# A change to a kernel

A Trainium2 kernel in raw Bass. Each change is traced through the code before it is run; then its result is given, and at the end why.

## The inputs

From the reference program:

~~~python
kernel_name = 'mk_adj_resnorm_d4_adj_r2_8dc669'
~~~

The reference program's inputs, by name, type and shape:

~~~text
x: float32 [32, 256, 256]
adj: float32 [32, 256, 256]
nodemask: bool [32, 256]
L0_gnn_W: float32 [256, 512]
L1_gnn_W1: float32 [256, 256]
L1_gnn_b1: float32 [256]
L1_gnn_W2: float32 [256, 256]
L1_gnn_b2: float32 [256]
L1_gnn_W3: float32 [256, 256]
L1_gnn_b3: float32 [256]
L2_gnn_W_qkv: float32 [256, 1536]
L2_gnn_W_out: float32 [512, 256]
L2_gnn_b_out: float32 [256]
L3_gnn_W_qk: float32 [128, 256]
L3_gnn_W_v: float32 [256, 256]
~~~

## The kernel

This version passes the check below. Parts that the changes do not touch are left out, as marked.

~~~python
from contextlib import ExitStack
import numpy as np
import concourse.bass as bass
from concourse import mybir
F32 = mybir.dt.float32
F32R = mybir.dt.float32r
ALU = mybir.AluOpType
ACT = mybir.ActivationFunctionType
AX = mybir.AxisListType
def graph_blocks_kernel(nc, x, adj, nodemask, L0_W, L1_W1, L1_b1, L1_W2, L1_b2, L1_W3, L1_b3,
                        L2_Wqkv, L2_Wout, L2_bout, L3_Wqk, L3_Wv, out):
    G, N, F = x.shape
    P = 128
    NT = N // P
    FT = F // P
    D = 64
    HEADS = L2_Wout.shape[0] // D
    PAIRS = HEADS // 2
    INNER = HEADS * D
    LN_EPS, DEG_EPS = 1e-5, 1e-6
    MIX = 0.33
    QK_SCALE = D ** -0.5
    BIG = 2.0 ** 100
# ... lines 24 to 28 left out
    with ctx:
        def sb(name, shape, dt=F32):
            return ctx.enter_context(nc.sbuf_tensor(name, shape, dt))
        def sem(name):
            return ctx.enter_context(nc.semaphore(name))
        def sems(name, n=2):
            return [sem(f"{name}_{i}") for i in range(n)]
        w0_raw = sb("w0_raw", [P, F // P, 2 * F])
        w123_raw = sb("w123_raw", [P, 3, FT, F])
# ... lines 38 to 55 left out
        adj_sb = sb("adj_sb", [P, 2, NT, N])
        mask_u8 = sb("mask_u8", [1, 2, N], nodemask.dtype)
        mask_row = sb("mask_row", [1, N], F32R)
        mask2 = sb("mask2", [P, NT, N])
        exp_adj = sb("exp_adj", [P, NT, N])
# ... lines 61 to 96 left out
        gate_sum = sb("gate_sum", [1, 1])
        gate_rsum = sb("gate_rsum", [1, 1])
        gate_exp = sb("gate_exp", [1, N])
        gate_prob = sb("gate_prob", [1, N])
        gate_col = sb("gate_col", [P, NT])
        x4_pre = sb("x4_pre", [P, NT, F])
        y_sb = sb("y_sb", [P, 2, NT, F])
        bn = sb("bn", [P, 4, NT, 6])
        mv = sb("mv", [P, 4, NT, 2])
        rstd = sb("rstd", [P, 4, NT])
        bank_f = ctx.enter_context(nc.psum_tensor("bank_f", [P, 3, 512], F32))
        bank_d = ctx.enter_context(nc.psum_tensor("bank_d", [P, 2, 512], F32))
        bank_q = ctx.enter_context(nc.psum_tensor("bank_q", [P, 512], F32))
        bank_t = ctx.enter_context(nc.psum_tensor("bank_t", [P, 512], F32))
        bank_o = ctx.enter_context(nc.psum_tensor("bank_o", [P, 512], F32))
        def halves(ap):
            return ap.rearrange("p (a b) -> p a b", a=2)
        dma_weights, dma_biases = sem("dma_weights"), sem("dma_biases")
        dma_graph = sems("dma_graph")
        dma_out = sem("dma_out")
        pool_const, pool_ident, pool_mask_row, pool_adj_sum, pool_extra, pool_minus_big = (
            sem(n) for n in ("pool_const", "pool_ident", "pool_mask_row", "pool_adj_sum",
                             "pool_extra", "pool_minus_big"))
        pool_rstd = sems("pool_rstd", 4)
        pool_x1_b3, pool_x2_bout = sem("pool_x1_b3"), sem("pool_x2_bout")
        (pe_w, pe_mask2, pe_xT, pe_adjT, pe_proj0, pe_agg, pe_x1T, pe_gcn, pe_x2T, pe_v, pe_y, pe_x3T,
         pe_proj3, pe_adjk, pe_gate_row, pe_gate_col) = (
            sem(n) for n in ("pe_w", "pe_mask2", "pe_xT", "pe_adjT", "pe_proj0", "pe_agg", "pe_x1T", "pe_gcn",
                             "pe_x2T", "pe_v", "pe_y", "pe_x3T", "pe_proj3", "pe_adjk", "pe_gate_row",
                             "pe_gate_col"))
        pe_sup, pe_hid = sems("pe_sup", 3), sems("pe_hid")
        pe_qk, pe_pv = sems("pe_qk"), sems("pe_pv")
        pe_scores = [sems(f"pe_scores{i}_") for i in range(2)]
        pe_probT = [sems(f"pe_probT{i}_") for i in range(2)]
        (act_w, act_mask2, act_xT, act_adjT, act_deg, act_exp_adj, act_sup0, act_self, act_x1T, act_x2T, act_v,
         act_x3T, act_qkv3, act_gate_exp, act_gate_col) = (
            sem(n) for n in ("act_w", "act_mask2", "act_xT", "act_adjT", "act_deg", "act_exp_adj", "act_sup0", "act_self",
                             "act_x1T", "act_x2T", "act_v", "act_x3T", "act_qkv3", "act_gate_exp",
                             "act_gate_col"))
        act_sup, act_hid = sems("act_sup", 3), sems("act_hid")
        act_qk, act_exp, act_oT = sems("act_qk"), sems("act_exp"), sems("act_oT")
        act_probT = [sems(f"act_probT{i}_") for i in range(2)]
        (dve_w, dve_zero, dve_xT, dve_adjT, dve_deg, dve_rdeg, dve_sup0, dve_agg, dve_x1_pre, dve_x1, dve_x1T,
         dve_x2_pre, dve_x2, dve_x2T, dve_x3_pre, dve_x3, dve_x3T, dve_k3_hi, dve_k3, dve_gate, dve_gate_max,
         dve_gate_shift, dve_gate_rsum, dve_gate_prob, dve_x4_pre, dve_y) = (
            sem(n) for n in ("dve_w", "dve_zero", "dve_xT", "dve_adjT", "dve_deg", "dve_rdeg", "dve_sup0",
                             "dve_agg", "dve_x1_pre", "dve_x1", "dve_x1T", "dve_x2_pre", "dve_x2", "dve_x2T",
                             "dve_x3_pre", "dve_x3", "dve_x3T", "dve_k3_hi", "dve_k3", "dve_gate",
                             "dve_gate_max", "dve_gate_shift", "dve_gate_rsum", "dve_gate_prob", "dve_x4_pre",
                             "dve_y"))
        dve_sup, dve_hid_hi, dve_hid = sems("dve_sup", 3), sems("dve_hid_hi"), sems("dve_hid")
        dve_bn, dve_mv, dve_var = sems("dve_bn", 4), sems("dve_mv", 4), sems("dve_var", 4)
        dve_qk, dve_rsum, dve_oT = sems("dve_qk"), sems("dve_rsum"), sems("dve_oT")
        dve_scores = [sems(f"dve_scores{i}_") for i in range(2)]
        dve_prob = [sems(f"dve_prob{i}_") for i in range(2)]
        def reuse(eng, semaphore, n):
            if not isinstance(n, int) or n > 0:
                eng.wait_ge(semaphore, n)
        class Counts:
            def __init__(self, eng, s):
                keep = (lambda v: v) if isinstance(s, int) else eng.snap
                self.tail = keep(s) if not isinstance(s, int) else s
                self.att = keep(s + 1)
                self.front = keep(s + 2)
                self.two = [keep(2 * s), keep(2 * s + 1), keep(2 * s + 2)]
            def pair(self, p, back=0):
                return self.two[1 + p // 2 - back]
        def slots(eng, slot, last_step=None):
            slot(0, 0, tail=False, front=True)
            with eng.Fori(0, G // 2 - 1) as u:
                slot(2 * u + 1, 1, tail=True, front=True)
                slot(2 * u + 2, 0, tail=True, front=True)
            slot(G - 1, 1, tail=True, front=False)
        WEIGHT_DMAS, BIAS_DMAS = 8, 4
        TILES_W = 5
        block = ctx.enter_context(nc.Block())
        @block.sync
        def _(sp):
            def load(g, b):
                sp.dma_start(x_sb[:, b], x_d[bass.ds(g, 1)].rearrange("g p n f -> (g p) n f")) \
                    .then_inc(dma_graph[b], 16)
                sp.dma_start(adj_sb[:, b], adj_d[bass.ds(g, 1)].rearrange("g p n f -> (g p) n f")) \
                    .then_inc(dma_graph[b], 16)
                sp.dma_start(mask_u8[:, b], nodemask[bass.ds(g, 1)]).then_inc(dma_graph[b], 16)
            def store(g, b):
                sp.dma_start(out_d[bass.ds(g, 1)].rearrange("g p n f -> (g p) n f"), y_sb[:, b]) \
                    .then_inc(dma_out, 16)
            sp.sem_inc(dma_out, 32)
            load(0, 0)
            sp.dma_start(w0_raw[:, :, :], L0_W.rearrange("(n p) f -> p n f", p=P)).then_inc(dma_weights, 16)
            for i, w in enumerate((L1_W1, L1_W2, L1_W3)):
                sp.dma_start(w123_raw[:, i], w.rearrange("(k p) h -> p k h", p=P)).then_inc(dma_weights, 16)
            sp.dma_start(wqkv_raw[:, :, :], L2_Wqkv.rearrange("(k p) h -> p k h", p=P)).then_inc(dma_weights, 16)
            sp.dma_start(wout_raw[:, :, :], L2_Wout.rearrange("(k p) h -> p k h", p=P)).then_inc(dma_weights, 16)
            sp.dma_start(wqk3_raw[:, :], L3_Wqk).then_inc(dma_weights, 16)
            sp.dma_start(wv3_raw[:, :, :], L3_Wv.rearrange("(n p) f -> p n f", p=P)).then_inc(dma_weights, 16)
            sp.dma_start(b1_col[:, :], L1_b1.rearrange("(k p) -> p k", p=P), allow_slow_non_contiguous=True) \
                .then_inc(dma_biases, 16)
            sp.dma_start(b2_col[:, :], L1_b2.rearrange("(k p) -> p k", p=P), allow_slow_non_contiguous=True) \
                .then_inc(dma_biases, 16)
            sp.dma_start(b3_row[:, :], L1_b3.rearrange("(a f) -> a f", a=1).broadcast_to([P, F])) \
                .then_inc(dma_biases, 16)
            sp.dma_start(bout_row[:, :], L2_bout.rearrange("(a f) -> a f", a=1).broadcast_to([P, F])) \
                .then_inc(dma_biases, 16)
            load(1, 1)
            def slot(s, b, tail=True, prefetch=True):
                done = s + 1 if isinstance(s, int) else sp.snap(s + 1)
                if prefetch:
                    g = s + 2 if isinstance(s, int) else sp.snap(s + 2)
                    sp.wait_ge(pool_const, 1)
                    sp.wait_ge(dve_x1_pre, done)
                    sp.wait_ge(pe_adjT, done)
                    sp.wait_ge(pool_adj_sum, done)
                    sp.wait_ge(pool_mask_row, done)
                    load(g, b)
                if tail:
                    g = s - 1 if isinstance(s, int) else sp.snap(s - 1)
                    before = 16 * s + 16 if isinstance(s, int) else sp.snap(16 * s + 16)
                    sp.wait_ge(pool_const, 1)
                    sp.wait_ge(dve_y, s if isinstance(s, int) else sp.snap(s + 0))
                    sp.wait_ge(dma_out, before)
                    store(g, 1 - b)
            slot(0, 0, tail=False)
            with sp.Fori(0, G // 2 - 2) as u:
                slot(2 * u + 1, 1)
                slot(2 * u + 2, 0)
            slot(G - 3, 1)
            slot(G - 2, 0, prefetch=False)
            slot(G - 1, 1, prefetch=False)
            slot(G, 0, prefetch=False)
            sp.wait_ge(dma_out, 32 + 16 * G)
        @block.gpsimd
        def _(pool):
            def fixed_wait():
                pool.wait_ge(pool_const, 1)
            nc.gpsimd.memset(one[:, :], 1.0)
            nc.gpsimd.memset(minus_half[:, :], -0.5).then_inc(pool_const, 1)
            nc.gpsimd.memset(ident[:, :], 0.0).then_inc(pool_ident, 1)
            pool.wait_ge(pool_ident, 1)
            nc.gpsimd.affine_select(out=ident[:, :], in_=ident[:, :], compare_op=ALU.not_equal, fill=1.0,
                                    base=0, pattern=[[-1, P]], channel_multiplier=1).then_inc(pool_ident, 1)
            def front_inputs(n, b, loaded, before=0):
                fixed_wait()
                pool.wait_ge(dma_graph[b], loaded)
                reuse(pool, pe_mask2, before)
                nc.gpsimd.tensor_copy(mask_row[:, :], mask_u8[:, b]).then_inc(pool_mask_row, 1)
            def front_masks(n, b, before=0):
                pool.wait_ge(act_exp_adj, n)
                nc.gpsimd.tensor_tensor(exp_adj[:, :, :], exp_adj[:, :, :], adj_sb[:, b], ALU.add) \
                    .then_inc(pool_adj_sum, 1)
                pool.wait_ge(pool_adj_sum, n)
                pool.wait_ge(act_mask2, n)
                reuse(pool, dve_x3_pre, before)
                nc.gpsimd.tensor_tensor(extra[:, b], exp_adj[:, :, :], mask2[:, :, :], ALU.mult) \
                    .then_inc(pool_extra, 1)
                nc.gpsimd.tensor_scalar(minus_big[:, b], mask2[:, :, :], 1.0, BIG, ALU.subtract, ALU.mult) \
                    .then_inc(pool_minus_big, 1)
            def norm(k, n):
                pool.wait_ge(dve_var[k], n)
                nc.gpsimd.tensor_tensor(rstd[:, k], mv[:, k, :, 1], minus_half[:, :], ALU.pow) \
                    .then_inc(pool_rstd[k], 1)
            def add_row(src, row, dst, ready, done, n):
                pool.wait_ge(ready, n)
                last = nc.gpsimd.tensor_tensor(dst, src[:, :, :], row[:, :].unsqueeze(1).broadcast_to([P, NT, F]),
                                               ALU.add)
                last.then_inc(done, 1)
            def front(n, b, loaded):
                front_inputs(n, b, loaded)
                front_masks(n, b)
                norm(0, n)
                add_row(x1, b3_row, x1_b3[:, :, :], dve_x1, pool_x1_b3, n)
            pool.wait_ge(dma_biases, 16 * BIAS_DMAS)
            pool.wait_ge(pool_const, 1)
            front(1, 0, 48)
            norm(1, 1)
            add_row(x2, bout_row, x2_bout[:, 0], dve_x2, pool_x2_bout, 1)
            def slot(s, b, tail, front):
                c = Counts(pool, s)
                if front:
                    half = (s + 3) // 2 if isinstance(s, int) else None
                    loaded = 48 * half if half is not None else pool.snap(24 * (s + (3 if b else 2)))
                    front_inputs(c.front, 1 - b, loaded, c.att)
                    front_masks(c.front, 1 - b, c.tail)
                    norm(0, c.front)
                    add_row(x1, b3_row, x1_b3[:, :, :], dve_x1, pool_x1_b3, c.front)
                if tail:
                    norm(3, c.tail)
                norm(2, c.att)
                if front:
                    norm(1, c.front)
                    add_row(x2, bout_row, x2_bout[:, 1 - b], dve_x2, pool_x2_bout, c.front)
            slots(pool, slot)
            norm(3, G)
        @block.scalar
        def _(act):
            def copy(dst, src, scale=1.0):
                return nc.scalar.activation(dst, src, ACT.Copy, scale=scale)
            act.wait_ge(pe_w, 1)
            copy(w0[0][:, :, :], bank_f[:, 0:2, :]).then_inc(act_w, 1)
            act.wait_ge(pe_w, 2)
            copy(w3[0][:, :, :], bank_d[:, :, 0:L3C]).then_inc(act_w, 1)
            act.wait_ge(dma_weights, 16 * WEIGHT_DMAS)
            copy(w123[0][:, :, :, :], w123_raw[:, :, :, :]).then_inc(act_w, 1)
            for k in range(FT):
                last = copy(wqkv[0][:, k].rearrange("p i (h d) -> p i h d", d=D),
                            wqkv_raw[:, k].rearrange("p (h i d) -> p i h d", i=3, d=D))
            last.then_inc(act_w, 1)
            copy(wout[0][:, :, :], wout_raw[:, :, :]).then_inc(act_w, 1)
            act.wait_ge(dma_biases, 16 * BIAS_DMAS)
            def front_x(n, before=0):
                act.wait_ge(pe_mask2, n)
                reuse(act, pool_minus_big, before)
                copy(mask2[:, :, :], halves(bank_f[:, 0])).then_inc(act_mask2, 1)
                act.wait_ge(pe_xT, n)
                copy(fT[0][:, :, :], halves(bank_f[:, 1])).then_inc(act_xT, 1)
            def front_adj_t(n, b, before=0):
                act.wait_ge(pe_adjT, n)
                reuse(act, pe_adjk, before)
                copy(adjT[0][:, b], halves(bank_f[:, 2])).then_inc(act_adjT, 1)
            def front_from_adj(n, b, loaded, before=0):
                act.wait_ge(dma_graph[b], loaded)
                reuse(act, pool_extra, before)
                for t in range(NT):
                    last = nc.scalar.activation(adj_junk[:, t], adj_sb[:, b, t], ACT.Copy, accum_out=deg[:, t:t + 1])
                last.then_inc(act_deg, 1)
                nc.scalar.activation(exp_adj[:, :, :], adj_sb[:, b], ACT.Exp, scale=-1.0).then_inc(act_exp_adj, 1)
            def front_sup0(n):
                act.wait_ge(pe_proj0, n)
                copy(sup[0][:, :, :], bank_f[:, 0:2, F:2 * F]).then_inc(act_sup0, 1)
            def front_self(n):
                act.wait_ge(dve_sup0, n)
                copy(self_part[:, :, :], bank_f[:, 0:2, 0:F]).then_inc(act_self, 1)
            def hi(dst, bank, ready, n, done):
                act.wait_ge(ready, n)
                copy(dst, halves(bank)).then_inc(done, 1)
            def front_hidden(layer, n, bank, bias):
                act.wait_ge(pe_hid[layer], n)
                for h in range(FT):
                    last = nc.scalar.activation(hid[:, h], bank[:, h * N:(h + 1) * N], ACT.Relu,
                                                bias=bias[:, h:h + 1])
                last.then_inc(act_hid[layer], 1)
            def values(n):
                act.wait_ge(pe_v, n)
                copy(v_sb[:, :, :], bank_d[:, :, :], scale=MIX).then_inc(act_v, 1)
            def qk(p, c):
                act.wait_ge(pe_qk[p % 2], c.pair(p))
                copy(qT[0][:, p % 2], bank_q[:, 0:N])
                copy(kTz[0][0:D, p % 2, 0], bank_q[0:D, N:2 * N])
                copy(kTz[0][D:P, p % 2, 1], bank_q[D:P, N:2 * N]).then_inc(act_qk[p % 2], 1)
            def exps(p, c):
                for i in range(NT):
                    act.wait_ge(dve_scores[p % 2][i], c.pair(p))
                    for h in range(2):
                        last = nc.scalar.activation(prob[:, p % 2, i, h], prob[:, p % 2, i, h], ACT.Exp,
                                                    bias=shift[:, p % 2, h, i:i + 1], scale=-1.0,
                                                    accum_out=psum_exp[:, p % 2, h, i:i + 1])
                last.then_inc(act_exp[p % 2], 1)
            def probs_t(p, c):
                for h in range(2):
                    act.wait_ge(pe_probT[p % 2][h], c.pair(p))
                    reuse(act, pe_pv[p % 2], c.pair(p, 1))
                    copy(probT[:, p % 2, h], halves(bank_t[:, :])).then_inc(act_probT[p % 2][h], 1)
            def out_t(p, c):
                act.wait_ge(pe_pv[p % 2], c.pair(p))
                copy(oT[0][:, p], bank_o[:, 0:N]).then_inc(act_oT[p % 2], 1)
            def tail_qkv(n):
                act.wait_ge(pe_proj3, n)
                copy(qkv3[:, :, :], bank_d[:, :, 0:L3C]).then_inc(act_qkv3, 1)
            def tail_exp(n):
                act.wait_ge(dve_gate_shift, n)
                nc.scalar.activation(gate_exp[:, :], bank_o[0:1, 0:N], ACT.Exp, bias=gate_shift[:, :],
                                     accum_out=gate_sum[:, :]).then_inc(act_gate_exp, 1)
            def tail_col(n):
                act.wait_ge(pe_gate_col, n)
                copy(gate_col[:, :], bank_o[:, 0:NT]).then_inc(act_gate_col, 1)
            front_from_adj(1, 0, 48)
            front_x(1)
            front_adj_t(1, 0)
            front_sup0(1)
            front_self(1)
            hi(fT[0][:, :, :], bank_f[:, 0], pe_x1T, 1, act_x1T)
            hi(sup[0][:, :, :], bank_f[:, 1], pe_sup[0], 1, act_sup[0])
            front_hidden(0, 1, bank_f[:, 2], b1_col)
            hi(sup[0][:, :, :], bank_f[:, 0], pe_sup[1], 1, act_sup[1])
            front_hidden(1, 1, bank_f[:, 1], b2_col)
            hi(sup[0][:, :, :], bank_f[:, 2], pe_sup[2], 1, act_sup[2])
            hi(x2T[0][:, :, :], bank_f[:, 1], pe_x2T, 1, act_x2T)
            def slot(s, b, tail, front):
                c = Counts(act, s)
                values(c.att)
                qk(0, c)
                if tail:
                    hi(x3T[0][:, :, :], bank_o[:, :], pe_x3T, c.tail, act_x3T)
                if front:
                    front_x(c.front, c.att)
                if tail:
                    tail_qkv(c.tail)
                qk(1, c)
                if front:
                    half = (s + 3) // 2 if isinstance(s, int) else None
                    loaded = 48 * half if half is not None else act.snap(24 * (s + (3 if b else 2)))
                    front_from_adj(c.front, 1 - b, loaded, c.att)
                    front_adj_t(c.front, 1 - b, c.tail)
                exps(0, c)
                if front:
                    front_sup0(c.front)
                qk(2, c)
                if tail:
                    tail_exp(c.tail)
                if front:
                    front_self(c.front)
                exps(1, c)
                probs_t(0, c)
                qk(3, c)
                if tail:
                    tail_col(c.tail)
                out_t(0, c)
                exps(2, c)
                probs_t(1, c)
                if front:
                    hi(fT[0][:, :, :], bank_f[:, 0], pe_x1T, c.front, act_x1T)
                out_t(1, c)
                exps(3, c)
                if front:
                    hi(sup[0][:, :, :], bank_f[:, 1], pe_sup[0], c.front, act_sup[0])
                probs_t(2, c)
                if front:
                    front_hidden(0, c.front, bank_f[:, 2], b1_col)
                out_t(2, c)
                if front:
                    hi(sup[0][:, :, :], bank_f[:, 0], pe_sup[1], c.front, act_sup[1])
                probs_t(3, c)
                if front:
                    front_hidden(1, c.front, bank_f[:, 1], b2_col)
                out_t(3, c)
                if front:
                    hi(sup[0][:, :, :], bank_f[:, 2], pe_sup[2], c.front, act_sup[2])
                    act.wait_ge(pe_qk[1], c.pair(3))
                    hi(x2T[0][:, :, :], bank_f[:, 1], pe_x2T, c.front, act_x2T)
            slots(act, slot)
            hi(x3T[0][:, :, :], bank_o[:, :], pe_x3T, G, act_x3T)
            tail_qkv(G)
# ... lines 439 to 441 left out
        def _(dve):
            V = nc.vector
            def f32(ap):
                return ap.bitcast(F32)
            def lo(dst, src, hi_part):
                return V.tensor_tensor(dst, src, f32(hi_part), ALU.subtract)
            for part in range(2):
                V.memset(f32(kTz[part][D:P, :, 0]), 0.0)
                V.memset(f32(kTz[part][0:D, :, 1]), 0.0).then_inc(dve_zero, 1)
            dve.wait_ge(act_w, 1)
            lo(w0[1][:, :, :], bank_f[:, 0:2, :], w0[0][:, :, :]).then_inc(dve_w, 1)
            dve.wait_ge(act_w, 2)
            lo(w3[1][:, :, :], bank_d[:, :, 0:L3C], w3[0][:, :, :]).then_inc(dve_w, 1)
            dve.wait_ge(act_w, 3)
            lo(w123[1][:, :, :, :], w123_raw[:, :, :, :], w123[0][:, :, :, :]).then_inc(dve_w, 1)
            dve.wait_ge(act_w, 4)
            for k in range(FT):
                for i in range(3):
# ... lines 460 to 462 left out
            last.then_inc(dve_w, 1)
            dve.wait_ge(act_w, 5)
            lo(wout[1][:, :, :], wout_raw[:, :, :], wout[0][:, :, :]).then_inc(dve_w, 1)
            def split(parts, src, ready, n, done):
                dve.wait_ge(ready, n)
                lo(parts[1], src, parts[0]).then_inc(done, 1)
            def fixed_wait():
                dve.wait_ge(dve_zero, 2)
            def norm_stats(k, src, ready, n):
                dve.wait_ge(ready, n)
                for t in range(NT):
                    last = V.bn_stats(out=bn[:, k, t], in_=src[:, t])
                last.then_inc(dve_bn[k], 1)
                fixed_wait()
                dve.wait_ge(dve_bn[k], n)
                for t in range(NT):
                    last = V.bn_aggr(out=mv[:, k, t], in_=bn[:, k, t])
                last.then_inc(dve_mv[k], 1)
                dve.wait_ge(dve_mv[k], n)
                V.tensor_scalar(mv[:, k, :, 1], mv[:, k, :, 1], LN_EPS, None, ALU.add).then_inc(dve_var[k], 1)
            def norm_apply(k, src, dst, n, done):
                dve.wait_ge(pool_rstd[k], n)
                for t in range(NT):
                    last = V.tensor_scalar(dst[:, t], src[:, t], mv[:, k, t, 0:1], rstd[:, k, t:t + 1],
                                           ALU.subtract, ALU.mult)
                last.then_inc(done, 1)
            def front_x(n):
                split([a[:, :, :] for a in fT], halves(bank_f[:, 1]), act_xT, n, dve_xT)
            def front_adj_t(n, b):
                split([a[:, b] for a in adjT], halves(bank_f[:, 2]), act_adjT, n, dve_adjT)
            def front_degrees(n):
                dve.wait_ge(act_deg, n)
                V.tensor_scalar(rdeg[:, :], deg[:, :], DEG_EPS, None, ALU.max).then_inc(dve_deg, 1)
                dve.wait_ge(dve_deg, n)
                V.reciprocal(rdeg[:, :], rdeg[:, :]).then_inc(dve_rdeg, 1)
            def front_sup0(n):
                split([a[:, :, :] for a in sup], bank_f[:, 0:2, F:2 * F], act_sup0, n, dve_sup0)
            def front_agg(n, b):
                dve.wait_ge(pe_agg, n)
                dve.wait_ge(act_self, n)
                dve.wait_ge(dve_rdeg, n)
                for t in range(NT):
                    last = V.scalar_tensor_tensor(out=x1_pre[:, t], in0=bank_f[:, 2, t * F:(t + 1) * F],
                                                  scalar=rdeg[:, t:t + 1], in1=self_part[:, t],
                                                  op0=ALU.mult, op1=ALU.add)
                last.then_inc(dve_agg, 1)
                dve.wait_ge(dve_agg, n)
# ... lines 510 to 512 left out
            def front_hidden(layer, n):
                dve.wait_ge(act_hid[layer], n)
                V.tensor_copy(hidT[0][:, :, :], hid[:, :, :]).then_inc(dve_hid_hi[layer], 1)
                dve.wait_ge(dve_hid_hi[layer], n)
                lo(hidT[1][:, :, :], hid[:, :, :], hidT[0][:, :, :]).then_inc(dve_hid[layer], 1)
            def front_out(n):
                dve.wait_ge(pe_gcn, n)
                dve.wait_ge(pool_x1_b3, n)
                V.tensor_tensor(x2_pre[:, :, :], halves(bank_f[:, 0]), x1_b3[:, :, :], ALU.add) \
                    .then_inc(dve_x2_pre, 1)
                norm_stats(1, x2_pre, dve_x2_pre, n)
            def qk(p, c):
                dve.wait_ge(act_qk[p % 2], c.pair(p))
                lo(qT[1][:, p % 2], bank_q[:, 0:N], qT[0][:, p % 2])
                lo(kTz[1][0:D, p % 2, 0], bank_q[0:D, N:2 * N], kTz[0][0:D, p % 2, 0])
                lo(kTz[1][D:P, p % 2, 1], bank_q[D:P, N:2 * N], kTz[0][D:P, p % 2, 1]).then_inc(dve_qk[p % 2], 1)
            def scores(p, c, b):
                for i in range(NT):
                    fixed_wait()
                    dve.wait_ge(pe_scores[p % 2][i], c.pair(p))
                    if p == 0 and i == 0:
                        dve.wait_ge(pool_minus_big, c.att)
                    for h in range(2):
                        last = V.tensor_tensor_reduce(
                            out=prob[:, p % 2, i, h], in0=bank_d[:, i, h * N:(h + 1) * N],
                            in1=minus_big[:, b, i], scale=-QK_SCALE, scalar=3.0e38, op0=ALU.add, op1=ALU.min,
                            accum_out=shift[:, p % 2, h, i:i + 1])
                    last.then_inc(dve_scores[p % 2][i], 1)
            def probs(p, c, b):
                dve.wait_ge(act_exp[p % 2], c.pair(p))
                V.reciprocal(rsum[:, p % 2], psum_exp[:, p % 2]).then_inc(dve_rsum[p % 2], 1)
                dve.wait_ge(dve_rsum[p % 2], c.pair(p))
                for h in range(2):
                    for i in range(NT):
                        last = V.scalar_tensor_tensor(out=prob[:, p % 2, i, h], in0=prob[:, p % 2, i, h],
                                                      scalar=rsum[:, p % 2, h, i:i + 1], in1=extra[:, b, i],
                                                      op0=ALU.mult, op1=ALU.add)
                    last.then_inc(dve_prob[p % 2][h], 1)
            def out_t(p, c):
                dve.wait_ge(act_oT[p % 2], c.pair(p))
                lo(oT[1][:, p], bank_o[:, 0:N], oT[0][:, p]).then_inc(dve_oT[p % 2], 1)
            def attention_out(n, b):
                dve.wait_ge(pe_y, n)
                dve.wait_ge(pool_x2_bout, n)
                V.tensor_tensor(x3_pre[:, :, :], halves(bank_t[:, :]), x2_bout[:, b], ALU.add) \
                    .then_inc(dve_x3_pre, 1)
                norm_stats(2, x3_pre, dve_x3_pre, n)
            def tail_k(n):
                dve.wait_ge(act_qkv3, n)
                V.tensor_copy(k3[:, :, 0], qkv3[:, :, D:2 * D]).then_inc(dve_k3_hi, 1)
                dve.wait_ge(dve_k3_hi, n)
                lo(k3[:, :, 1], qkv3[:, :, D:2 * D], k3[:, :, 0]).then_inc(dve_k3, 1)
            def tail_gate(n):
                dve.wait_ge(pe_adjk, n)
                for t in range(NT):
                    last = V.tensor_tensor_reduce(
                        out=gate_junk[:, t], in0=bank_o[:, t * P:(t + 1) * P].rearrange("p (a d) -> p a d", a=2),
                        in1=qkv3[:, t, 0:D].unsqueeze(1).broadcast_to([P, 2, D]), scale=QK_SCALE, scalar=0.0,
                        op0=ALU.mult, op1=ALU.add, accum_out=gate[:, t:t + 1])
                last.then_inc(dve_gate, 1)
            def tail_max(n):
                dve.wait_ge(pe_gate_row, n)
                V.tensor_reduce(gate_max[:, :], bank_o[0:1, 0:N], AX.X, ALU.max).then_inc(dve_gate_max, 1)
                dve.wait_ge(dve_gate_max, n)
                V.tensor_scalar(gate_shift[:, :], gate_max[:, :], -1.0, None, ALU.mult).then_inc(dve_gate_shift, 1)
            def tail_prob(n):
                dve.wait_ge(act_gate_exp, n)
                V.reciprocal(gate_rsum[:, :], gate_sum[:, :]).then_inc(dve_gate_rsum, 1)
                dve.wait_ge(dve_gate_rsum, n)
                V.tensor_scalar(gate_prob[:, :], gate_exp[:, :], gate_rsum[:, :], None, ALU.mult) \
                    .then_inc(dve_gate_prob, 1)
            def tail_out(n):
                dve.wait_ge(act_gate_col, n)
                for t in range(NT):
                    last = V.scalar_tensor_tensor(out=x4_pre[:, t], in0=qkv3[:, t, 2 * D:L3C],
                                                  scalar=gate_col[:, t:t + 1], in1=x3[:, t],
                                                  op0=ALU.mult, op1=ALU.add)
                last.then_inc(dve_x4_pre, 1)
                norm_stats(3, x4_pre, dve_x4_pre, n)
            def tail_store(n, b, stored):
                dve.wait_ge(dma_out, stored)
                norm_apply(3, x4_pre, y_sb[:, b], n, dve_y)
            front_x(1)
            front_adj_t(1, 0)
            front_degrees(1)
            front_sup0(1)
            front_agg(1, 0)
            norm_apply(0, x1_pre, x1, 1, dve_x1)
            split([a[:, :, :] for a in fT], halves(bank_f[:, 0]), act_x1T, 1, dve_x1T)
            split([a[:, :, :] for a in sup], halves(bank_f[:, 1]), act_sup[0], 1, dve_sup[0])
            front_hidden(0, 1)
            split([a[:, :, :] for a in sup], halves(bank_f[:, 0]), act_sup[1], 1, dve_sup[1])
            front_hidden(1, 1)
            split([a[:, :, :] for a in sup], halves(bank_f[:, 2]), act_sup[2], 1, dve_sup[2])
            front_out(1)
            norm_apply(1, x2_pre, x2, 1, dve_x2)
            split([a[:, :, :] for a in x2T], halves(bank_f[:, 1]), act_x2T, 1, dve_x2T)
            def slot(s, b, tail, front):
                c = Counts(dve, s)
                qk(0, c)
                if tail:
                    split([a[:, :, :] for a in x3T], halves(bank_o[:, :]), act_x3T, c.tail, dve_x3T)
                if front:
                    front_x(c.front)
                if tail:
                    tail_k(c.tail)
                qk(1, c)
                if front:
                    front_degrees(c.front)
                    front_adj_t(c.front, 1 - b)
                scores(0, c, b)
                if tail:
                    tail_gate(c.tail)
                if front:
                    front_sup0(c.front)
                probs(0, c, b)
                qk(2, c)
                if tail:
                    tail_max(c.tail)
                scores(1, c, b)
# ... lines 633 to 644 left out
                if front:
                    split([a[:, :, :] for a in fT], halves(bank_f[:, 0]), act_x1T, c.front, dve_x1T)
                probs(2, c, b)
                out_t(1, c)
# ... lines 649 to 651 left out
                if tail:
                    tail_store(c.tail, 1 - b, 16 * s + 0 if isinstance(s, int) else dve.snap(16 * s))
                probs(3, c, b)
                if front:
# ... lines 656 to 661 left out
                if front:
                    split([a[:, :, :] for a in sup], halves(bank_f[:, 2]), act_sup[2], c.front, dve_sup[2])
                attention_out(c.att, b)
                if front:
                    front_out(c.front)
                norm_apply(2, x3_pre, x3, c.att, dve_x3)
                if front:
                    norm_apply(1, x2_pre, x2, c.front, dve_x2)
                    split([a[:, :, :] for a in x2T], halves(bank_f[:, 1]), act_x2T, c.front, dve_x2T)
            slots(dve, slot)
            split([a[:, :, :] for a in x3T], halves(bank_o[:, :]), act_x3T, G, dve_x3T)
# ... lines 673 to 679 left out
        def _(pe):
            mm = nc.tensor.matmul
            PASSES = ((0, 0), (0, 1), (1, 0))
            def product(dst, terms):
                count = len(terms) * len(PASSES)
                n = 0
                for left, right in terms:
                    for a, b in PASSES:
                        last = mm(dst, left[a], right[b], start=n == 0, stop=n == count - 1)
                        n += 1
                return last
            def cut(parts, *index):
                return [a[index] for a in parts]
            A = slice(None)
            def block_of(i, size=P):
                return slice(i * size, (i + 1) * size)
            def transpose_tiles(bank, src):
                for r in range(2):
                    for t in range(2):
                        last = nc.tensor.transpose(bank[:, r * N + t * P:r * N + (t + 1) * P],
                                                   src[:, t, block_of(r)], ident[:, :])
                return last
            pe.wait_ge(pool_ident, 2)
            pe.wait_ge(dma_weights, 16 * WEIGHT_DMAS)
            for k in range(FT):
                for part in range(2):
                    for o in range(FT):
                        last = nc.tensor.transpose(bank_f[:, k, part * F + o * P:part * F + (o + 1) * P],
                                                   w0_raw[:, o, part * F + k * P:part * F + (k + 1) * P],
                                                   ident[:, :])
            last.then_inc(pe_w, 1)
            for k in range(FT):
                nc.tensor.transpose(bank_d[:, k, 0:P], wqk3_raw[:, block_of(k)], ident[:, :])
                for o in range(FT):
                    last = nc.tensor.transpose(bank_d[:, k, P + o * P:P + (o + 1) * P],
                                               wv3_raw[:, o, block_of(k)], ident[:, :])
            last.then_inc(pe_w, 1)
            pe.wait_ge(dve_w, TILES_W)
            pe.wait_ge(dve_zero, 2)
            def front_transposes(n, b, loaded, before=0):
                pe.wait_ge(pool_mask_row, n)
                for t in range(NT):
                    last = mm(bank_f[:, 0, t * N:(t + 1) * N], mask_row[:, block_of(t)], mask_row[:, :],
                              start=True, stop=True)
                last.then_inc(pe_mask2, 1)
                pe.wait_ge(dma_graph[b], loaded)
                reuse(pe, dve_x2T, before)
                transpose_tiles(bank_f[:, 1], x_sb[:, b]).then_inc(pe_xT, 1)
                transpose_tiles(bank_f[:, 2], adj_sb[:, b]).then_inc(pe_adjT, 1)
            def front_project(n):
                pe.wait_ge(dve_xT, n)
                pe.wait_ge(act_mask2, n)
                for t in range(NT):
                    last = product(bank_f[:, t, :], [(cut(fT, A, k, block_of(t)), cut(w0, A, k)) for k in range(FT)])
                last.then_inc(pe_proj0, 1)
            def adj_times_support(bank, b):
                for t in range(NT):
                    last = product(bank[:, t * F:(t + 1) * F],
                                   [(cut(adjT, A, b, k, block_of(t)), cut(sup, A, k)) for k in range(NT)])
                return last
            def front_aggregate(n, b):
                pe.wait_ge(dve_sup0, n)
                pe.wait_ge(dve_adjT, n)
                adj_times_support(bank_f[:, 2], b).then_inc(pe_agg, 1)
            def front_x1_transpose(n):
                pe.wait_ge(dve_x1, n)
                transpose_tiles(bank_f[:, 0], x1).then_inc(pe_x1T, 1)
            def front_support(layer, n, bank, src, ready):
                pe.wait_ge(ready, n)
                for t in range(NT):
                    last = product(bank[:, t * F:(t + 1) * F],
                                   [(cut(src, A, k, block_of(t)), cut(w123, A, layer, k)) for k in range(FT)])
                last.then_inc(pe_sup[layer], 1)
            def front_hidden(layer, n, bank, b):
                pe.wait_ge(dve_sup[layer], n)
                for h in range(FT):
                    last = product(bank[:, h * N:(h + 1) * N],
                                   [(cut(sup, A, k, block_of(h)), cut(adjT, A, b, k)) for k in range(NT)])
                last.then_inc(pe_hid[layer], 1)
            def front_out(n, b):
                pe.wait_ge(dve_sup[2], n)
                adj_times_support(bank_f[:, 0], b).then_inc(pe_gcn, 1)
            def front_x2_transpose(n):
                pe.wait_ge(dve_x2, n)
                transpose_tiles(bank_f[:, 1], x2).then_inc(pe_x2T, 1)
            def values(n):
                pe.wait_ge(dve_x2T, n)
                for t in range(NT):
                    last = product(bank_d[:, t, :],
                                   [(cut(x2T, A, k, block_of(t)), cut(wqkv, A, k, 2)) for k in range(FT)])
                last.then_inc(pe_v, 1)
            def qk(p, c):
                reuse(pe, dve_qk[(p - 1) % 2], c.pair(p - 1) if p else c.two[0])
                for i in range(2):
                    last = product(bank_q[:, i * N:(i + 1) * N],
                                   [(cut(wqkv, A, k, i, block_of(p)), cut(x2T, A, k)) for k in range(FT)])
                last.then_inc(pe_qk[p % 2], 1)
            def scores(p, c):
                pe.wait_ge(dve_qk[p % 2], c.pair(p))
                for i in range(NT):
                    if p:
                        pe.wait_ge(dve_scores[(p - 1) % 2][i], c.pair(p - 1))
                    product(bank_d[:, i, :],
                            [(cut(qT, A, p % 2, block_of(i)),
                              [a[:, p % 2].rearrange("p h n -> p (h n)") for a in kTz])]) \
                        .then_inc(pe_scores[p % 2][i], 1)
            def probs_t(p, c, before):
                for h in range(2):
                    pe.wait_ge(dve_prob[p % 2][h], c.pair(p))
                    if h:
                        pe.wait_ge(act_probT[p % 2][0], c.pair(p))
                    elif p:
                        pe.wait_ge(act_probT[(p - 1) % 2][1], c.pair(p - 1))
                    else:
                        reuse(pe, dve_x3_pre, before)
                    transpose_tiles(bank_t[:, :], prob[:, p % 2, :, h]).then_inc(pe_probT[p % 2][h], 1)
            def attend(p, c, bank_free, free_at):
                pe.wait_ge(act_probT[p % 2][1], c.pair(p))
                if p == 0:
                    pe.wait_ge(act_v, c.att)
                reuse(pe, bank_free, free_at)
                for k in range(NT):
                    for h in range(2):
                        last = mm(bank_o[h * D:(h + 1) * D, 0:N], v_sb[:, k, (2 * p + h) * D:(2 * p + h + 1) * D],
                                  probT[:, p % 2, h, k], start=k == 0, stop=k == NT - 1)
                last.then_inc(pe_pv[p % 2], 1)
            def project_out(c):
                pe.wait_ge(dve_oT[0], c.pair(2))
                pe.wait_ge(dve_oT[1], c.pair(3))
                for t in range(NT):
                    last = product(bank_t[:, t * F:(t + 1) * F],
                                   [(cut(oT, A, p, block_of(t)), cut(wout, A, p)) for p in range(PAIRS)])
                last.then_inc(pe_y, 1)
            def tail_transpose(n):
                pe.wait_ge(dve_x3, n)
                transpose_tiles(bank_o[:, :], x3).then_inc(pe_x3T, 1)
            def tail_project(n, after_v):
                pe.wait_ge(dve_x3T, n)
                reuse(pe, act_v, after_v)
                for t in range(NT):
                    last = product(bank_d[:, t, 0:L3C],
                                   [(cut(x3T, A, k, block_of(t)), cut(w3, A, k)) for k in range(FT)])
                last.then_inc(pe_proj3, 1)
            def tail_adj_k(n, b):
                pe.wait_ge(dve_k3, n)
                for t in range(NT):
                    at = t * P
                    for k in range(NT):
                        mm(bank_o[:, at:at + 2 * D], adjT[0][:, b, k, block_of(t)],
                           k3[:, k].rearrange("p a d -> p (a d)"), start=k == 0, stop=False)
                    for k in range(NT):
                        last = mm(bank_o[:, at:at + D], adjT[1][:, b, k, block_of(t)], k3[:, k, 0],
                                  start=False, stop=k == NT - 1)
                last.then_inc(pe_adjk, 1)
            def tail_gate_row(n):
                pe.wait_ge(dve_gate, n)
                for t in range(NT):
                    last = nc.tensor.transpose(bank_o[0:1, t * P:(t + 1) * P], gate[:, t:t + 1], ident[:, :])
                last.then_inc(pe_gate_row, 1)
            def tail_gate_col(n):
                pe.wait_ge(dve_gate_prob, n)
                for t in range(NT):
                    last = mm(bank_o[:, t:t + 1], gate_prob[:, block_of(t)], one[:, :], start=True, stop=True)
                last.then_inc(pe_gate_col, 1)
# ... lines 844 to 854 left out
            def slot(s, b, tail, front):
                c = Counts(pe, s)
                values(c.att)
                qk(0, c)
                if tail:
                    tail_transpose(c.tail)
                if front:
                    half = (s + 3) // 2 if isinstance(s, int) else None
                    loaded = 48 * half if half is not None else pe.snap(24 * (s + (3 if b else 2)))
                    front_transposes(c.front, 1 - b, loaded, c.att)
                if tail:
                    tail_project(c.tail, c.att)
                qk(1, c)
                if tail:
                    tail_adj_k(c.tail, 1 - b)
                if tail:
                    pe.wait_ge(act_qkv3, c.tail)
                scores(0, c)
                if front:
                    front_project(c.front)
                qk(2, c)
                if tail:
                    tail_gate_row(c.tail)
                scores(1, c)
                probs_t(0, c, c.tail)
                if front:
                    front_aggregate(c.front, 1 - b)
                qk(3, c)
                if tail:
                    tail_gate_col(c.tail)
                    attend(0, c, act_gate_col, c.tail)
                else:
                    attend(0, c, act_v, 0)
                scores(2, c)
                probs_t(1, c, 0)
                if front:
                    front_x1_transpose(c.front)
                attend(1, c, dve_oT[0], c.pair(0))
                scores(3, c)
                if front:
                    front_support(0, c.front, bank_f[:, 1], fT, dve_x1T)
                probs_t(2, c, 0)
                if front:
                    front_hidden(0, c.front, bank_f[:, 2], 1 - b)
                attend(2, c, dve_oT[1], c.pair(1))
                if front:
                    front_support(1, c.front, bank_f[:, 0], hidT, dve_hid[0])
                probs_t(3, c, 0)
                if front:
                    front_hidden(1, c.front, bank_f[:, 1], 1 - b)
                attend(3, c, dve_oT[0], c.pair(2))
                if front:
                    front_support(2, c.front, bank_f[:, 2], hidT, dve_hid[1])
                project_out(c)
                if front:
                    front_out(c.front, 1 - b)
                    front_x2_transpose(c.front)
# ... lines 912 to 917 left out
_INS = ["x", "adj", "nodemask", "L0_gnn_W", "L1_gnn_W1", "L1_gnn_b1", "L1_gnn_W2", "L1_gnn_b2", "L1_gnn_W3",
        "L1_gnn_b3", "L2_gnn_W_qkv", "L2_gnn_W_out", "L2_gnn_b_out", "L3_gnn_W_qk", "L3_gnn_W_v"]
def kernel(**inputs):
# ... lines 921 to 926 left out
    for name in _INS:
        a = _np.ascontiguousarray(inputs[name])
        arrays[f"in_{name}"] = a
        args.append(nc.dram_tensor(f"in_{name}", a.shape, _mybir.dt.from_np(a.dtype), kind="ExternalInput").ap())
    args.append(nc.dram_tensor("out_0", inputs["x"].shape, F32, kind="ExternalOutput").ap())
# ... lines 932 to 935 left out
~~~

## The check

Each version is built for the chip and then run in the instruction-level simulator with its race detector on. The run must end, and the outputs must be finite and agree with the reference within bounds. A version can fail by a data race, a semaphore race, a deadlock, NaN or inf, wrong values, a read of memory that it has not written, or a refusal by the build. The simulator fills memory that was never written with NaN and refuses most reads of bytes that still belong to an earlier tile. The race detector takes semaphore waits and drains, with what follows from them, as order. Queue order serves between TensorE's matmuls and transposes, except in the row-tile case below; on another engine it does not order a compute instruction's write after an earlier compute instruction's read, whatever the distance. It also counts as data races, when nothing orders them, two engines on one PSUM bank and 32-partition quadrant, reads included; two matmuls from different row tiles of one tiling mode into one bank and quadrant; and two Pool instructions in which different Q7 cores both read or both write the same 16 partitions, the cores being counted from each operand's start partition. A wait on an engine's compute instruction covers its earlier compute instructions. Most reads of SBUF or PSUM bytes last written under another tensor's name are refused, padding included.

## Change 1, to the kernel above

~~~diff
--- before.py
+++ after.py
@@ -114,8 +114,8 @@
         dma_weights, dma_biases = sem("dma_weights"), sem("dma_biases")
         dma_graph = sems("dma_graph")
         dma_out = sem("dma_out")
-        pool_const, pool_ident, pool_mask_row, pool_adj_sum, pool_extra, pool_minus_big = (
-            sem(n) for n in ("pool_const", "pool_ident", "pool_mask_row", "pool_adj_sum",
+        pool_const, pool_ident, pool_adj_sum, pool_extra, pool_minus_big = (
+            sem(n) for n in ("pool_const", "pool_ident", "pool_adj_sum",
                              "pool_extra", "pool_minus_big"))
         pool_rstd = sems("pool_rstd", 4)
         pool_x1_b3, pool_x2_bout = sem("pool_x1_b3"), sem("pool_x2_bout")
@@ -128,9 +128,9 @@
         pe_qk, pe_pv = sems("pe_qk"), sems("pe_pv")
         pe_scores = [sems(f"pe_scores{i}_") for i in range(2)]
         pe_probT = [sems(f"pe_probT{i}_") for i in range(2)]
-        (act_w, act_mask2, act_xT, act_adjT, act_deg, act_exp_adj, act_sup0, act_self, act_x1T, act_x2T, act_v,
+        (act_w, act_mask_row, act_mask2, act_xT, act_adjT, act_deg, act_exp_adj, act_sup0, act_self, act_x1T, act_x2T, act_v,
          act_x3T, act_qkv3, act_gate_exp, act_gate_col) = (
-            sem(n) for n in ("act_w", "act_mask2", "act_xT", "act_adjT", "act_deg", "act_exp_adj", "act_sup0", "act_self",
+            sem(n) for n in ("act_w", "act_mask_row", "act_mask2", "act_xT", "act_adjT", "act_deg", "act_exp_adj", "act_sup0", "act_self",
                              "act_x1T", "act_x2T", "act_v", "act_x3T", "act_qkv3", "act_gate_exp",
                              "act_gate_col"))
         act_sup, act_hid = sems("act_sup", 3), sems("act_hid")
@@ -207,7 +207,7 @@
                     sp.wait_ge(dve_x1_pre, done)
                     sp.wait_ge(pe_adjT, done)
                     sp.wait_ge(pool_adj_sum, done)
-                    sp.wait_ge(pool_mask_row, done)
+                    sp.wait_ge(act_mask_row, done)
                     load(g, b)
                 if tail:
                     g = s - 1 if isinstance(s, int) else sp.snap(s - 1)
@@ -227,19 +227,12 @@
             sp.wait_ge(dma_out, 32 + 16 * G)
         @block.gpsimd
         def _(pool):
-            def fixed_wait():
-                pool.wait_ge(pool_const, 1)
             nc.gpsimd.memset(one[:, :], 1.0)
             nc.gpsimd.memset(minus_half[:, :], -0.5).then_inc(pool_const, 1)
             nc.gpsimd.memset(ident[:, :], 0.0).then_inc(pool_ident, 1)
             pool.wait_ge(pool_ident, 1)
             nc.gpsimd.affine_select(out=ident[:, :], in_=ident[:, :], compare_op=ALU.not_equal, fill=1.0,
                                     base=0, pattern=[[-1, P]], channel_multiplier=1).then_inc(pool_ident, 1)
-            def front_inputs(n, b, loaded, before=0):
-                fixed_wait()
-                pool.wait_ge(dma_graph[b], loaded)
-                reuse(pool, pe_mask2, before)
-                nc.gpsimd.tensor_copy(mask_row[:, :], mask_u8[:, b]).then_inc(pool_mask_row, 1)
             def front_masks(n, b, before=0):
                 pool.wait_ge(act_exp_adj, n)
                 nc.gpsimd.tensor_tensor(exp_adj[:, :, :], exp_adj[:, :, :], adj_sb[:, b], ALU.add) \
@@ -260,22 +253,18 @@
                 last = nc.gpsimd.tensor_tensor(dst, src[:, :, :], row[:, :].unsqueeze(1).broadcast_to([P, NT, F]),
                                                ALU.add)
                 last.then_inc(done, 1)
-            def front(n, b, loaded):
-                front_inputs(n, b, loaded)
+            def front(n, b):
                 front_masks(n, b)
                 norm(0, n)
                 add_row(x1, b3_row, x1_b3[:, :, :], dve_x1, pool_x1_b3, n)
             pool.wait_ge(dma_biases, 16 * BIAS_DMAS)
             pool.wait_ge(pool_const, 1)
-            front(1, 0, 48)
+            front(1, 0)
             norm(1, 1)
             add_row(x2, bout_row, x2_bout[:, 0], dve_x2, pool_x2_bout, 1)
             def slot(s, b, tail, front):
                 c = Counts(pool, s)
                 if front:
-                    half = (s + 3) // 2 if isinstance(s, int) else None
-                    loaded = 48 * half if half is not None else pool.snap(24 * (s + (3 if b else 2)))
-                    front_inputs(c.front, 1 - b, loaded, c.att)
                     front_masks(c.front, 1 - b, c.tail)
                     norm(0, c.front)
                     add_row(x1, b3_row, x1_b3[:, :, :], dve_x1, pool_x1_b3, c.front)
@@ -303,6 +292,10 @@
             last.then_inc(act_w, 1)
             copy(wout[0][:, :, :], wout_raw[:, :, :]).then_inc(act_w, 1)
             act.wait_ge(dma_biases, 16 * BIAS_DMAS)
+            def front_mask(n, b, loaded, before=0):
+                act.wait_ge(dma_graph[b], loaded)
+                reuse(act, pe_mask2, before)
+                copy(mask_row[:, :], mask_u8[:, b]).then_inc(act_mask_row, 1)
             def front_x(n, before=0):
                 act.wait_ge(pe_mask2, n)
                 reuse(act, pool_minus_big, before)
@@ -369,6 +362,7 @@
             def tail_col(n):
                 act.wait_ge(pe_gate_col, n)
                 copy(gate_col[:, :], bank_o[:, 0:NT]).then_inc(act_gate_col, 1)
+            front_mask(1, 0, 48)
             front_from_adj(1, 0, 48)
             front_x(1)
             front_adj_t(1, 0)
@@ -383,6 +377,10 @@
             hi(x2T[0][:, :, :], bank_f[:, 1], pe_x2T, 1, act_x2T)
             def slot(s, b, tail, front):
                 c = Counts(act, s)
+                if front:
+                    half = (s + 3) // 2 if isinstance(s, int) else None
+                    loaded = 48 * half if half is not None else act.snap(24 * (s + (3 if b else 2)))
+                    front_mask(c.front, 1 - b, loaded, c.att)
                 values(c.att)
                 qk(0, c)
                 if tail:
@@ -393,8 +391,6 @@
                     tail_qkv(c.tail)
                 qk(1, c)
                 if front:
-                    half = (s + 3) // 2 if isinstance(s, int) else None
-                    loaded = 48 * half if half is not None else act.snap(24 * (s + (3 if b else 2)))
                     front_from_adj(c.front, 1 - b, loaded, c.att)
                     front_adj_t(c.front, 1 - b, c.tail)
                 exps(0, c)
@@ -530,8 +526,6 @@
                 for i in range(NT):
                     fixed_wait()
                     dve.wait_ge(pe_scores[p % 2][i], c.pair(p))
-                    if p == 0 and i == 0:
-                        dve.wait_ge(pool_minus_big, c.att)
                     for h in range(2):
                         last = V.tensor_tensor_reduce(
                             out=prob[:, p % 2, i, h], in0=bank_d[:, i, h * N:(h + 1) * N],
@@ -609,6 +603,7 @@
             split([a[:, :, :] for a in x2T], halves(bank_f[:, 1]), act_x2T, 1, dve_x2T)
             def slot(s, b, tail, front):
                 c = Counts(dve, s)
+                dve.wait_ge(pool_minus_big, c.att)
                 qk(0, c)
                 if tail:
                     split([a[:, :, :] for a in x3T], halves(bank_o[:, :]), act_x3T, c.tail, dve_x3T)
@@ -717,7 +712,7 @@
             pe.wait_ge(dve_w, TILES_W)
             pe.wait_ge(dve_zero, 2)
             def front_transposes(n, b, loaded, before=0):
-                pe.wait_ge(pool_mask_row, n)
+                pe.wait_ge(act_mask_row, n)
                 for t in range(NT):
                     last = mm(bank_f[:, 0, t * N:(t + 1) * N], mask_row[:, block_of(t)], mask_row[:, :],
                               start=True, stop=True)
~~~

### Trace

1. The hunks, in order.
 - Names: `pool_mask_row` goes and `act_mask_row` comes, so the semaphore count is unchanged.
 - sync `slot`: the prefetch waits `act_mask_row` instead of `pool_mask_row`.
 - gpsimd: `fixed_wait` and `front_inputs` go (waits on `pool_const`, `dma_graph[b]`, `pe_mask2`; write of `mask_row`). `front` loses `loaded`, and the slot loses the `loaded` snap.
 - scalar: new `front_mask` (reads `mask_u8[:, b]`, writes `mask_row`). It is called in the prologue and at slot start, and the `loaded` computation moves there.
 - vector: `pool_minus_big >= c.att` moves from `scores(0)` to slot start.
 - tensor: `front_transposes` waits `act_mask_row`.

2. Operands of the new `copy(mask_row[:, :], mask_u8[:, b])`. Both are [1, N] in SBUF on partition 0. The Trainium skill gives ScalarE read and write access to SBUF and fp32 internal compute. ACT already writes F32R tiles such as `w0[0]`. A mask value of 0 or 1 converts exactly. The uint8 input as such is not listed for ScalarE by the skill, but the "any dtype" entry for its PSUM reads shows conversion on load. No objection follows from the rules.

3. Who writes `mask_u8` before the ACT read? The DMA of `load(g, b)`, 48 per load on `dma_graph[b]`.
 - Prologue: `front_mask(1, 0, 48)` needs all three DMAs of graph 0.
 - Slot 0, b=0: buffer 1, half = 3//2 = 1, value 48, graph 1's first load.
 - Slot 1, b=1: 24*(1+3) = 96 on buffer 0, graph 2, its second load.
 - Slot 2, b=0: 24*(2+2) = 96 on buffer 1, graph 3.
 - Slot G-2 is even with b=0: 24*G on buffer 1, where graph G-1 is load number G/2, and 48*G/2 = 24*G.
 - Slot G-1 has `front=False`.
 Every value is exact and complete.

4. Can the DMA overwrite `mask_u8` while ACT still reads it? In sync slot s, `load(s+2, b)` waits `act_mask_row >= s+1`. Count s+1 is graph s, held in buffer b. For s=0, graph 2 waits count 1, the prologue copy. The wait `sp.wait_ge(act_mask_row, done)` closes this.

5. `mask_row` write against earlier PE reads: `reuse(act, pe_mask2, before)` with before = c.att = s+1. Slot 0 waits 1 (prologue mask matmuls), slot 1 waits 2, slot G-2 waits G-1. Each count is the mask product of the preceding graph, whose last matmul carries the increment. The PE read waits `act_mask_row >= n`, n = s+2, raised by the copy itself. Both directions are held.

6. Does the earlier position on ACT form a cycle? ACT slot s now blocks before `values` and `qk(0)` until graph s+1 is loaded. Sync issues that load in its slot s-1, after `dve_x1_pre`, `pe_adjT`, `pool_adj_sum` and `act_mask_row` all reach s. Count s comes from slot s-2 fronts (for s=1, from the prologue). Ahead of it lies sync slot s-2's tail, waiting `dve_y >= s-2`, which DVE raises in slot s-2. None needs ACT slot s. For s=0 the load is `load(1, 1)`, issued unconditionally. `pe_mask2 >= s+1` comes from PE slot s-1. PE's next demand, `act_mask_row >= s+2`, is the first thing ACT does in the slot. No cycle.

7. Prologue cycle? ACT reaches `front_mask` after its five weight copies. These need `pe_w`, the weight DMAs and the biases. PE waits `dve_w >= 5`, which needs `act_w` 1 to 5, before waiting `act_mask_row`. ACT's copies do not wait for the fronts, so it ends.

8. What did Pool lose? Its `adj_sb` read had a direct `dma_graph` wait. Now it has `pool.wait_ge(act_exp_adj, n)`, and `front_from_adj(n)` on ACT waits the same `dma_graph[b]` at `loaded` before the Exp. Order follows transitively. The `pe_mask2` wait guarded only `mask_row`, which Pool no longer writes. `exp_adj` is ACT's and then Pool's, with `act_exp_adj` and `reuse(act, pool_extra, before)` both kept. `extra` and `minus_big` keep `reuse(pool, dve_x3_pre, before)`.

9. The removed in-loop `pool_const` wait: `minus_half` is read by `norm`. Before `front(1, 0)` the line `pool.wait_ge(pool_const, 1)` remains, and nothing decrements that semaphore in the printed lines. The constant is never rewritten.

10. What rode on the old Pool semaphore elsewhere? PE's wait on `pool_mask_row` also covered earlier Pool work.
 - PE reads of Pool data are `ident` and `one`. `pe.wait_ge(pool_ident, 2)` comes after both memsets on Pool.
 - Sync still waits `pool_adj_sum`, Pool's last read of `adj_sb`; `pe_adjT` covers the `x_sb` transposes before it.
 - ACT overwriting `mask2` still waits `pool_minus_big >= s+1`.
 - ACT overwriting `exp_adj` still waits `pool_extra >= s+1`.
 - DVE overwriting `x1` waits `pool_rstd[0]` at s+2, after Pool's `add_row` at s+1.
 None depended on the removed wait.

11. The DVE move: `pool_minus_big >= s+1` at slot start. Slot 0 needs 1, from Pool's prologue. A middle slot s needs Pool slot s-1's `front_masks(s+1)`, which waits `act_exp_adj`, `act_mask2` at s+1 and `dve_x3_pre >= s-1`, all before DVE slot s. Slot G-1 needs G, raised in Pool slot G-2. The wait is earlier than the reads of `minus_big` and `extra`, so coverage only grows. The threshold waits on one engine's increasing increments. No hang and no lost order.

12. Could a later load raise `dma_graph[b]` while a waiter on the older value is unordered? The waiters are ACT twice and PE once. The next load of that buffer follows `act_mask_row`, `pool_adj_sum` (after `act_exp_adj`) and `pe_adjT`, so all three have passed. Pool's removed wait leaves no waiter. `front_from_adj` reuses `loaded`, defined at slot start under the same `if front`.

13. Left-out lines: parts of `front_agg`, `slot` and `kernel` are not visible, and nothing is assumed about them.

14. Weighing: no printed access loses its order. The riskiest new access is ACT's read of `mask_u8` against the prefetch DMA, closed by `sp.wait_ge(act_mask_row, done)`. The riskiest new position is the ACT wait at slot start, which needs only work of earlier slots. The forecast is a clean run, with slight doubt over the dropped fixed wait.

Verdict before the run: it passes the check (chance of passing: 87 in 100).

### Result

The version passed the check.

## Why change 1 passed

A near version was refused by the build:

~~~text
AssertionError: tensor_tensor on nc.gpsimd: mult with in0 dt.uint8, in1 dt.uint8 and out dt.float32r has no Pool-engine datapath: with a floating-point out the Pool engine runs only pow, or add, subtract and mult on floating-point inputs (neuron-cc: NCC_IBIR766 "the Pool engine only supports pow/add/subtract/mult for float TensorTensor", or NCC_IXCG966 / NCC_IXCG083 when in0 is a 32- or 64-bit integer); use nc.vector.tensor_tensor
  line 228, in graph_blocks_kernel: @block.gpsimd
  line 268, in _: front(1, 0, 48)
  line 262, in front: front_inputs(n, b, loaded)
  line 239, in front_inputs: nc.gpsimd.tensor_tensor(mask_row[:, :], mask_u8[:, b], mask_u8[:, b], ALU.mult) \
~~~

From that version to this one (the hunks that bear on the fault; 6 others are left out):

~~~diff
--- before.py
+++ after.py
@@ -208,5 +208,5 @@
                     sp.wait_ge(pe_adjT, done)
                     sp.wait_ge(pool_adj_sum, done)
-                    sp.wait_ge(pool_mask_row, done)
+                    sp.wait_ge(act_mask_row, done)
                     load(g, b)
                 if tail:
@@ -234,9 +234,4 @@
             nc.gpsimd.affine_select(out=ident[:, :], in_=ident[:, :], compare_op=ALU.not_equal, fill=1.0,
                                     base=0, pattern=[[-1, P]], channel_multiplier=1).then_inc(pool_ident, 1)
-            def front_inputs(n, b, loaded, before=0):
-                pool.wait_ge(dma_graph[b], loaded)
-                reuse(pool, pe_mask2, before)
-                nc.gpsimd.tensor_tensor(mask_row[:, :], mask_u8[:, b], mask_u8[:, b], ALU.mult) \
-                    .then_inc(pool_mask_row, 1)
             def front_masks(n, b, before=0):
                 pool.wait_ge(act_exp_adj, n)
@@ -302,4 +293,8 @@
             copy(wout[0][:, :, :], wout_raw[:, :, :]).then_inc(act_w, 1)
             act.wait_ge(dma_biases, 16 * BIAS_DMAS)
+            def front_mask(n, b, loaded, before=0):
+                act.wait_ge(dma_graph[b], loaded)
+                reuse(act, pe_mask2, before)
+                copy(mask_row[:, :], mask_u8[:, b]).then_inc(act_mask_row, 1)
             def front_x(n, before=0):
                 act.wait_ge(pe_mask2, n)
@@ -368,4 +363,5 @@
                 act.wait_ge(pe_gate_col, n)
                 copy(gate_col[:, :], bank_o[:, 0:NT]).then_inc(act_gate_col, 1)
+            front_mask(1, 0, 48)
             front_from_adj(1, 0, 48)
             front_x(1)
@@ -382,4 +378,8 @@
             def slot(s, b, tail, front):
                 c = Counts(act, s)
+                if front:
+                    half = (s + 3) // 2 if isinstance(s, int) else None
+                    loaded = 48 * half if half is not None else act.snap(24 * (s + (3 if b else 2)))
+                    front_mask(c.front, 1 - b, loaded, c.att)
                 values(c.att)
                 qk(0, c)
@@ -715,5 +713,5 @@
             pe.wait_ge(dve_zero, 2)
             def front_transposes(n, b, loaded, before=0):
-                pe.wait_ge(pool_mask_row, n)
+                pe.wait_ge(act_mask_row, n)
                 for t in range(NT):
                     last = mm(bank_f[:, 0, t * N:(t + 1) * N], mask_row[:, block_of(t)], mask_row[:, :],
~~~

The line most open to a build refusal is the one that makes the fp32r mask row from byte data. The near version did it on Pool with `nc.gpsimd.tensor_tensor(mask_row[:, :], mask_u8[:, b], mask_u8[:, b], ALU.mult)`. The message gives the rule: with a floating-point out, Pool runs only pow, or add, subtract and mult on floating-point inputs. Both inputs there are uint8 and the out is float32r. It was raised from `front(1, 0, 48)`, before any simulation, so that run says nothing about order.

This version makes the row with `copy(mask_row[:, :], mask_u8[:, b])` on the scalar engine, a one-input `ACT.Copy` that the build accepted.

The handoff moved with it, and by the code it holds. `act.wait_ge(dma_graph[b], loaded)` orders the DMA before the read. `reuse(act, pe_mask2, before)` orders the matmuls of the preceding graph before the overwrite. `pe.wait_ge(act_mask_row, n)` orders the new row before its matmuls, and `sp.wait_ge(act_mask_row, done)` keeps the prefetch off `mask_u8`. Pool's `adj_sb` read stays ordered through `act_exp_adj`, raised after ACT's own `dma_graph[b]` wait. A version without one of these waits: not run.

On a chip. No chip run of this version is shown, and a pass in the simulator leaves that open.

The trace in hindsight. The forecast was right. Steps 2 to 5 decided it: operands, load counts and both directions on `mask_row` and `mask_u8`; recounted, 48, 96, 96 and 24*G hold. One slip, harmless, in step 7: "These need `pe_w`, the weight DMAs and the biases". The copies do not need the biases; `act.wait_ge(dma_biases, 16 * BIAS_DMAS)` stands after the last of them, so it holds `front_mask` and what follows (the bias reads of `front_hidden` among them), not the copies. Step 2 leaned on an inference from PSUM reads, and took the mask as 0 or 1 without a printed value; the pass settles that the build takes the uint8 to F32R copy and that the values agree in this check. Step 14's doubt over the dropped `fixed_wait` is settled for the simulator.

To carry over. When a dtype-converting write moves to another engine or instruction, check first that this instruction on that engine takes the input and output dtypes, then that every order the moved write needs (data loaded, old readers done, new readers, buffer refill) holds again for the new one.
